# A change to a kernel

A Trainium2 kernel in Tile for eight cores. Each change is traced through the code before it is run; then its result is given, and at the end why.

## The inputs

From the reference program:

~~~python
kernel_name = 'mk_seq_postln_d1_jaxref_r4_94e149'
~~~

The reference program's inputs, by name, type and shape, before any split over the cores:

~~~text
L0_attn_x: bfloat16 [16, 1024, 256]
L0_attn_qW: bfloat16 [4, 64, 64]
L0_attn_qb: bfloat16 [4, 64]
L0_attn_kW: bfloat16 [4, 64, 64]
L0_attn_kb: bfloat16 [4, 64]
L0_attn_vW: bfloat16 [4, 64, 64]
L0_attn_vb: bfloat16 [4, 64]
L0_attn_oW: bfloat16 [4, 64, 64]
L0_attn_ob: bfloat16 [4, 64]
L0_attn_J: bfloat16 [256]
L0_ffn_router_w: bfloat16 [16, 256]
L0_ffn_correction_bias: bfloat16 [16]
L0_ffn_gate_w: bfloat16 [16, 256, 64]
L0_ffn_up_w: bfloat16 [16, 256, 64]
L0_ffn_down_w: bfloat16 [16, 64, 256]
L0_ffn_shared_gate_w: bfloat16 [512, 256]
L0_ffn_shared_up_w: bfloat16 [512, 256]
L0_ffn_shared_down_w: bfloat16 [256, 512]
~~~

## The kernel

This version passes the check below. Parts that the changes do not touch are left out, as marked.

~~~python
import math
import numpy as np
import ml_dtypes
import concourse.bass as bass
import concourse.tile as tile
from concourse import mybir
BF = mybir.dt.bfloat16
F32 = mybir.dt.float32
I32 = mybir.dt.int32
AF = mybir.ActivationFunctionType
OP = mybir.AluOpType
AX = mybir.AxisListType
T = 1024
NB = 2
D = 256
def input_shard_spec():
    return {"L0_attn_x": (("core_a", "core_b", "hbm"), None, None)}
def _constants():
    f = np.zeros((128, 128 * (1 + 8 + 8 + 16) + 128), np.float32)
    ident = np.eye(128, dtype=np.float32)
    ns = np.zeros((128, 8, 128), np.float32)
    rb = np.zeros((128, 8, 128), np.float32)
# ... lines 23 to 42 left out
MIX = [[0, 1, 2, 3], [5, 0, 3, 6], [6, 7, 0, 1], [7, 2, 5, 0]]
BSIGN = np.array([[1, 1, 1, 1], [-1, 1, -1, 1], [-1, 1, 1, -1], [-1, -1, 1, 1]], np.float32)
def kernel(tc: tile.TileContext, ins: dict, outs: list) -> None:
    nc = tc.nc
    I = {k.replace("L0_", ""): v for k, v in ins.items()}
# ... lines 48 to 54 left out
    with ExitStack() as es:
        P1 = es.enter_context(tc.sbuf_pool(name="p1", bufs=1))
        P2 = es.enter_context(tc.sbuf_pool(name="p2", bufs=2))
        PP = es.enter_context(tc.sbuf_pool(name="pp", bufs=16))
        PB = es.enter_context(tc.tile_pool(name="big", bufs=3, space=bass.MemoryType.PSUM))
        PM = es.enter_context(tc.tile_pool(name="misc", bufs=2, space=bass.MemoryType.PSUM))
        DR = es.enter_context(tc.tile_pool(name="dram", bufs=2, space=bass.MemoryType.DRAM))
        def big():
            return PB.tile([128, 2, 512], F32, name="big")
        def misc():
            return PM.tile([128, 512], F32, name="misc")
        xtok = P1.tile([128, NB, 8, D], BF, name="xtok")
        def load_x(b, hf, eng):
            eng.dma_start(
                out=xtok[:, b, 4 * hf : 4 * hf + 4, :],
                in_=x_in[b, 512 * hf : 512 * hf + 512, :].rearrange("(n p) c -> p n c", p=128),
            )
        wst = {}
        for m in ("k", "q", "v"):
            wst[m] = P1.tile([128, 8, 64], BF, name="wst_" + m)
        bst = P1.tile([4, 4, 64], BF, name="bst")
        sgn = P1.tile([4, 4], F32, name="sgn")
        const = P1.tile([128, cb_np.shape[1]], BF, name="const")
        identf = P1.tile([128, 128], F32, name="identf")
# ... lines 79 to 100 left out
        epsc = P1.tile([128, 1], F32, name="epsc")
# ... lines 102 to 104 left out
        NSEL = const[:, o_ : o_ + 1024].rearrange("p (i m) -> p i m", i=8)
        o_ += 1024
        RBC = const[:, o_ : o_ + 1024].rearrange("p (i m) -> p i m", i=8)
        o_ += 1024
        SSEL = const[:, o_ : o_ + 128].rearrange("p (g m) -> p g m", g=4)
        o_ += 128
        SBC = const[:, o_ : o_ + 2048].rearrange("p (q g m) -> p q g m", q=4, g=4)
        wq = P1.tile([128, 2, 4, 4, 32], BF, name="wq")
        wk = P1.tile([128, 2, 4, 4, 32], BF, name="wk")
        wv = P1.tile([128, 2, 4, 64], BF, name="wv")
        nc.gpsimd.memset(wk[:], 0.0)
        nc.gpsimd.memset(wq[:], 0.0)
        bl = P1.tile([4, 2, 4, 4, 32], BF, name="bl")
        nc.vector.memset(bl[:], 0.0)
        ones4 = P1.tile([4, 128], BF, name="ones4")
        nc.vector.memset(ones4[:], 1.0)
        V = [P1.tile([128, 8, 288], BF, name="V%d" % b) for b in range(NB)]
        def build(m, dst, engs):
            nc.vector.tensor_scalar_mul(wst[m][:, 4:8, :], wst[m][:, 0:4, :], -1.0)
            n = 0
            for ci in range(4):
                h0 = 64 * (ci % 2)
                kc = ci // 2
                for co in range(4):
                    src = wst[m][h0 : h0 + 64, MIX[ci][co], :]
                    if m != "v":
                        s = src.rearrange("p (g d) -> p g d", g=4)
                        d = dst[h0 : h0 + 64, kc, :, co, 0:16]
                    else:
                        s = src
                        d = dst[h0 : h0 + 64, kc, co, :]
                    e = engs[n % len(engs)]
                    n += 1
                    if e is nc.scalar:
                        e.copy(d, s)
                    else:
                        e.tensor_copy(d, s)
# ... lines 142 to 161 left out
        bcol = P1.tile([128, 8], F32, name="bcol")
        nc.vector.tensor_copy(bcol[:], pb_[:, 0:8])
        blr = P1.tile([4, 2, 4, 64], BF, name="blr")
# ... lines 165 to 170 left out
        brow = P1.tile([128, 2, 256], F32, name="brow")
        nc.vector.tensor_copy(brow[:], pr_[:].rearrange("p (m o) -> p m o", m=2))
        xT = [P1.tile([128, 2, T], BF, name="xT%d" % b) for b in range(NB)]
        KT = [P1.tile([128, 4, T], BF, name="KT%d" % b) for b in range(NB)]
        QT = [P1.tile([128, 4, T], BF, name="QT%d" % b) for b in range(NB)]
        def xpose(b, hf, head):
            t = misc()
            tb = t[:].bitcast(BF).rearrange("p (k n) -> p k n", k=2)
            for i in range(4):
                for kc in range(2):
                    nc.tensor.transpose(
                        tb[:, kc, 128 * i : 128 * i + 128],
                        xtok[:, b, 4 * hf + i, 128 * kc : 128 * kc + 128],
                        ident,
                    )
            nc.vector.tensor_copy(xT[b][:, :, 512 * hf : 512 * hf + 512], tb)
        class Norm:
            pass
        def combo(st, i):
            g = 2 * st.gp + i // 4
            return g, "kq"[(i // 2) % 2], i % 2
        def norm_begin(b, gp, head):
            st = Norm()
            st.b, st.gp, st.head = b, gp, head
            st.qb = P1.tile([128, 8, 512], BF, name="qb")
            st.sq = P1.tile([128, 8, 512], BF, name="sq")
            return st
        def norm_proj(st, pair):
            t = big()
            for h in range(2):
                g, m, blk = combo(st, 2 * pair + h)
                w = wk if m == "k" else wq
                for kc in range(2):
                    nc.tensor.matmul(
                        t[:, h, :],
                        lhsT=w[:, kc, g, :, :].rearrange("p c d -> p (c d)"),
                        rhs=xT[st.b][:, kc, 512 * blk : 512 * blk + 512],
                        start=(kc == 0),
                        stop=(kc == 1),
                    )
            g, m, blk = combo(st, 2 * pair)
            mi = 1 if m == "k" else 0
            col = bcol[:, 4 * mi + g : 4 * mi + g + 1]
            qv = st.qb[:, 2 * pair : 2 * pair + 2, :]
            sv = st.sq[:, 2 * pair : 2 * pair + 2, :]
            if st.head:
                nc.scalar.activation(qv, t[:], AF.Identity, bias=col)
                nc.vector.tensor_tensor(sv, qv, qv, op=OP.mult)
            else:
                nc.vector.tensor_scalar_add(qv, t[:], col)
                nc.gpsimd.tensor_tensor(sv, qv, qv, op=OP.mult)
        def newton(y, v, iters, pool, tag, last=None):
            sh = list(v.shape)
            vh = pool.tile(sh, F32, name=tag + "_vh")
            t = pool.tile(sh, F32, name=tag + "_t")
            nc.vector.tensor_scalar(
                y.bitcast(I32), v.bitcast(I32), -0.5, 1597463007.0, op0=OP.mult, op1=OP.add
            )
            nc.vector.tensor_scalar_mul(vh[:], v, -0.5)
            for k in range(iters):
                nc.vector.tensor_tensor(t[:], y, y, op=OP.mult)
                nc.vector.tensor_tensor(t[:], t[:], vh[:], op=OP.mult)
                dst = last if (last is not None and k == iters - 1) else y
                nc.vector.scalar_tensor_tensor(dst, t[:], 1.5, y, op0=OP.add, op1=OP.mult)
        def norm_sum(st):
            n2 = misc()
            for i in range(8):
                nc.tensor.matmul(n2[:], lhsT=NSEL[:, i, :], rhs=st.sq[:, i, :], start=(i == 0), stop=(i == 7))
            y = P1.tile([128, 512], F32, name="ny")
            st.r = P1.tile([128, 512], BF, name="nr")
            nc.scalar.activation(y[:], n2[:], AF.Ln, bias=epsc[:])
            nc.scalar.activation(st.r[:], y[:], AF.Exp, scale=-0.5)
        def norm_mul(st, pair):
            t = big()
            for h in range(2):
                i = 2 * pair + h
                nc.tensor.matmul(t[:, h, :], lhsT=RBC[:, i, :], rhs=st.r[:], start=True, stop=True)
            g, m, blk = combo(st, 2 * pair)
            dst = KT[st.b] if m == "k" else QT[st.b]
            nc.vector.tensor_tensor(
                dst[:, g, :],
                st.qb[:, 2 * pair : 2 * pair + 2, :].rearrange("p a n -> p (a n)"),
                t[:].rearrange("p a n -> p (a n)"),
                op=OP.mult,
            )
        def vproj(b, pr):
            t = misc()
            for h in range(2):
                st = 2 * pr + h
                for kc in range(2):
                    nc.tensor.matmul(
                        t[:, 256 * h : 256 * h + 256],
                        lhsT=xT[b][:, kc, 128 * st : 128 * st + 128],
                        rhs=wv[:, kc, :, :].rearrange("p c o -> p (c o)"),
                        start=(kc == 0),
                        stop=(kc == 1),
                    )
            for h in range(2):
                st = 2 * pr + h
                nc.vector.tensor_tensor(
                    V[b][:, st, 0:272].rearrange("p (h d) -> p h d", d=17)[:, :, 0:16],
                    t[:, 256 * h : 256 * h + 256].rearrange("p (h d) -> p h d", d=16),
                    brow[:, 0, :].rearrange("p (h d) -> p h d", d=16),
                    op=OP.add,
                )
        def norm_pieces(b, gp, head):
            ps = []
            box = {}
            def beg():
                box["s"] = norm_begin(b, gp, head)
                norm_proj(box["s"], 0)
            ps.append(beg)
            for pr in range(1, 4):
                ps.append(lambda pr=pr: norm_proj(box["s"], pr))
            ps.append(lambda: norm_sum(box["s"]))
            for pr in range(4):
                ps.append(lambda pr=pr: norm_mul(box["s"], pr))
            return ps
        def v_pieces(b):
            return [lambda pr=pr: vproj(b, pr) for pr in range(4)]
        xpose(0, 0, True)
        xpose(0, 1, True)
        for p in norm_pieces(0, 0, True):
            p()
        early = [lambda: build("v", wv, [nc.gpsimd])] + v_pieces(0) + norm_pieces(0, 1, False)
        def proj_b1():
            return (
                [lambda: xpose(1, 0, False), lambda: xpose(1, 1, False)]
                + norm_pieces(1, 0, False)
                + v_pieces(1)
                + norm_pieces(1, 1, False)
            )
        wo = P1.tile([128, 4, 256], BF, name="wo")
        wg = P1.tile([128, 2, 1536], BF, name="wg")
        wu = P1.tile([128, 2, 1536], BF, name="wu")
        wd = P1.tile([128, 12, 256], BF, name="wd")
        rw = P1.tile([128, 2, 16], F32, name="rw")
        cbias = P1.tile([128, 16], F32, name="cbias")
        def late_weights():
            ps = []
            def loads():
                nc.gpsimd.memset(wo[:], 0.0)
                ost = P1.tile([16, 4, 8, 64], BF, name="ost", tag="qb")
# ... lines 314 to 330 left out
            def p0():
                box["ost"] = loads()
                sst = P1.tile([128, 3, 4, 256], BF, name="sst", tag="sq")
# ... lines 334 to 343 left out
                rst = P1.tile([16, 256], BF, name="rst")
                nc.sync.dma_start(out=rst[:], in_=I["ffn_router_w"][:, :])
                cst = P1.tile([128, 16], BF, name="cst")
                nc.sync.dma_start(
                    out=cst[:], in_=I["ffn_correction_bias"][:].unsqueeze(0).partition_broadcast(128)
                    if False
                    else bass_bcast(I["ffn_correction_bias"], 128, 16)
                )
                box.update(sst=sst, rst=rst, cst=cst)
            ps.append(p0)
            def p1():
                ost = box["ost"]
                nc.gpsimd.tensor_scalar(ost[:, :, 4:8, :], ost[:, :, 0:4, :], -1.0, 0.0, op0=OP.mult, op1=OP.add)
                for ci in range(4):
                    for co in range(4):
                        nc.gpsimd.tensor_copy(
                            wo[32 * ci : 32 * ci + 16, :, 64 * co : 64 * co + 64], ost[:, :, MIX[ci][co], :]
                        )
                nc.gpsimd.tensor_copy(cbias[:], box["cst"][:])
            ps.append(p1)
            def tr(which, half):
                sst = box["sst"]
                t = misc()
                tb = t[:].bitcast(BF)
                if which < 2:
                    dst = (wg, wu)[which]
                    for kc in range(2):
                        for i in range(2):
                            n = 2 * half + i
                            nc.tensor.transpose(
                                tb[:, 256 * kc + 128 * i : 256 * kc + 128 * i + 128],
                                sst[:, which, n, 128 * kc : 128 * kc + 128],
                                ident,
                            )
                    nc.vector.tensor_copy(
                        dst[:, :, 1024 + 256 * half : 1024 + 256 * half + 256],
                        tb[:, 0:512].rearrange("p (k n) -> p k n", k=2),
                    )
                else:
                    src = sst[:, 2].rearrange("p a c -> p (a c)").rearrange("p (n s) -> p n s", n=2)
                    for i in range(2):
                        ch = 2 * half + i
                        for n in range(2):
                            nc.tensor.transpose(
                                tb[:, 256 * i + 128 * n : 256 * i + 128 * n + 128],
                                src[:, n, 128 * ch : 128 * ch + 128],
                                ident,
                            )
                    nc.vector.tensor_scalar_mul(
                        wd[:, 8 + 2 * half : 10 + 2 * half, :],
                        tb[:, 0:512].rearrange("p (k n) -> p k n", k=2),
                        0.5,
                    )
            for which in range(3):
                for half in range(2):
                    ps.append(lambda which=which, half=half: tr(which, half))
            def rt():
                t = misc()
                tb = t[:].bitcast(BF)
                for kc in range(2):
                    nc.tensor.transpose(
                        tb[:, 16 * kc : 16 * kc + 16], box["rst"][:, 128 * kc : 128 * kc + 128], ident[0:16, 0:16]
                    )
                nc.vector.tensor_copy(rw[:], tb[:, 0:32].rearrange("p (k e) -> p k e", k=2))
            ps.append(rt)
            return ps
        def bass_bcast(h, p, n):
            a = h[:]
            return bass.AP(tensor=a.tensor, offset=a.offset, ap=[[0, p], [1, n]])
        class Blk:
            pass
        def attn_units(b, t0, TB):
            nsc = 512 // TB
            U = 8 // nsc
            B = Blk()
            B.b, B.t0, B.TB = b, t0, TB
            B.P = {}
            B.O = P2.tile([128, 4, TB], BF, name="O")
            def unit(g, u):
                tl = [big(), big()]
                for s in range(nsc):
                    sc = nsc * u + s
                    for j in range(4):
                        nc.tensor.matmul(
                            tl[j // 2][:, j % 2, s * TB : (s + 1) * TB],
                            lhsT=KT[b][32 * j : 32 * j + 32, g, 128 * sc : 128 * sc + 128],
                            rhs=QT[b][32 * j : 32 * j + 32, g, t0 : t0 + TB],
                            start=True,
                            stop=True,
                        )
                for k in range(2):
                    p = PP.tile([128, 2, 512], BF, name="P")
                    nc.scalar.activation(p[:], tl[k][:], AF.Exp, scale=0.25)
                    B.P[(g, u, k)] = p
            def burst(g):
                av = misc()
                for sc in range(8):
                    u, s = sc // nsc, sc % nsc
                    for j in range(4):
                        h = 4 * j + g
                        nc.tensor.matmul(
                            av[32 * j : 32 * j + 32, 0:TB],
                            lhsT=V[b][:, sc, 17 * h : 17 * h + 32],
                            rhs=B.P[(g, u, j // 2)][:, j % 2, s * TB : (s + 1) * TB],
                            start=(sc == 0),
                            stop=(sc == 7),
                        )
                nc.vector.tensor_copy(B.O[:, g, :], av[:, 0:TB])
            B.units = [(g, u) for g in range(4) for u in range(U)]
            B.U = U
            B.unit, B.burst = unit, burst
            return B
        def post_pieces(B):
            b, t0, TB = B.b, B.t0, B.TB
            nq = TB // 128
            ps = []
            S = Blk()
            def sums():
# ... lines 462 to 471 left out
                S.rc = P2.tile([128, 128], BF, name="rc")
                with nc.allow_low_precision(reason="softmax denominators, used in bf16"):
                    nc.vector.reciprocal(S.rc[0 : 32 * nq, :], cs[0 : 32 * nq, 0:128])
                S.On = P1.tile([128, 4, TB], BF, name="On")
            ps.append(sums)
            def bc(g):
                t = misc()
                for q in range(nq):
                    nc.tensor.matmul(
                        t[:, 128 * q : 128 * q + 128],
                        lhsT=SBC[0 : 32 * nq, q, g, :],
                        rhs=S.rc[0 : 32 * nq, :],
                        start=True,
                        stop=True,
                    )
                nc.vector.tensor_tensor(S.On[:, g, :], B.O[:, g, :], t[:, 0:TB], op=OP.mult)
            for g in range(4):
                ps.append(lambda g=g: bc(g))
            def ln_stats(y, mv, i):
                st = P2.tile([128, 6], F32, name="bst6")
                nc.vector.bn_stats(st[:], y)
                nc.vector.bn_aggr(mv[:, i, :], st[:])
            def ln_rstd(mv, n, tag):
                v = P2.tile([128, n], F32, name=tag + "v")
                y = P2.tile([128, n], F32, name=tag + "y")
                nc.vector.tensor_scalar_add(v[:], mv[:, 0:n, 1], 1e-5)
                newton(y[:], v[:], 3, P2, tag)
                return y
            def oproj(pr):
                if pr == 0:
                    S.y = P1.tile([128, nq, 256], F32, name="y1")
                    S.mv = P2.tile([128, 4, 2], F32, name="mv1")
                n = min(2, nq)
                t = misc()
                for i in range(n):
                    tt = 2 * pr + i
                    xt = (t0 // 128) + tt
                    xb = P2.tile([128, 256], F32, name="xb")
                    nc.gpsimd.tensor_tensor(xb[:], xtok[:, b, xt, :], brow[:, 1, :], op=OP.add)
                    for g in range(4):
                        nc.tensor.matmul(
                            t[:, 256 * i : 256 * i + 256],
                            lhsT=S.On[:, g, 128 * tt : 128 * tt + 128],
                            rhs=wo[:, g, :],
                            start=(g == 0),
                            stop=(g == 3),
                        )
                    nc.vector.tensor_tensor(S.y[:, tt, :], t[:, 256 * i : 256 * i + 256], xb[:], op=OP.add)
                    ln_stats(S.y[:, tt, :], S.mv, tt)
            for pr in range(max(1, nq // 2)):
                ps.append(lambda pr=pr: oproj(pr))
            def ln1():
                S.x1 = P2.tile([128, nq, 256], F32, name="x1")
                r = ln_rstd(S.mv, nq, "l1")
                for tt in range(nq):
                    nc.vector.tensor_scalar(
                        S.x1[:, tt, :], S.y[:, tt, :], S.mv[:, tt, 0:1], r[:, tt : tt + 1],
                        op0=OP.subtract, op1=OP.mult,
                    )
            ps.append(ln1)
            FB = min(256, TB)
            for f in range(TB // FB):
                ps += ffn_pieces(S, b, t0 + f * FB, f * FB // 128, FB, ln_stats, ln_rstd)
            return ps
        blk_no = [0]
        def ffn_pieces(S, b, t0, tt0, FB, ln_stats, ln_rstd):
            nt = FB // 128
            nch = 512 // FB
            F = Blk()
            ps = []
            def xt():
                t = misc()
                for kc in range(2):
                    for i in range(nt):
                        nc.tensor.transpose(
                            t[:, FB * kc + 128 * i : FB * kc + 128 * i + 128],
                            S.x1[:, tt0 + i, 128 * kc : 128 * kc + 128],
                            identf[:],
                        )
                F.xb = P2.tile([128, 2, FB], BF, name="x1Tb")
                F.xf = P1.tile([128, 2, FB], F32, name="x1Tf")
                tv = t[:, 0 : 2 * FB].rearrange("p (k n) -> p k n", k=2)
                nc.vector.tensor_copy(F.xb[:], tv)
                nc.vector.tensor_copy(F.xf[:], tv)
                F.h = P2.tile([128, 12, FB], BF, name="h")
            ps.append(xt)
            def router():
                n = nt
                t = misc()
                for i in range(n):
                    for kc in range(2):
                        nc.tensor.matmul(
                            t[:, 16 * i : 16 * i + 16],
                            lhsT=F.xf[:, kc, 128 * i : 128 * i + 128],
                            rhs=rw[:, kc, :],
                            start=(kc == 0),
                            stop=(kc == 1),
                        )
                R = lambda nm, sh: P1.tile([128] + sh, F32, name="r_" + nm)
                G = nc.vector
                s = R("s", [n, 16])
                sb = R("sb", [n, 16])
                nc.scalar.activation(s[:].rearrange("p n e -> p (n e)"), t[:, 0 : 16 * n], AF.Exp, scale=-1.0)
                G.tensor_scalar_add(s[:], s[:], 1.0)
                G.reciprocal(s[:], s[:])
# ... lines 577 to 619 left out
                G.tensor_scalar_mul(ws[:], ws[:], 0.5)
                G.tensor_tensor(s[:], s[:], ws[:].unsqueeze(2).to_broadcast([128, n, 16]), op=OP.mult)
                t2 = misc()
                for i in range(n):
                    nc.tensor.transpose(t2[0:16, 128 * i : 128 * i + 128], s[:, i, :], identf[:])
                ct = P2.tile([16, FB], BF, name="ct")
                G.tensor_copy(ct[:], t2[0:16, 0:FB])
                cd = DR.tile([16, 256], BF, name="cd")
                nc.sync.dma_start(out=cd[:, 0:FB], in_=ct[:])
                F.cb = P1.tile([128, 8, FB], BF, name="cb")
                a = cd[:, 0:FB]
                for e1 in range(2):
                    nc.sync.dma_start(
                        out=F.cb[64 * e1 : 64 * e1 + 64, :, :],
                        in_=bass.AP(
                            tensor=a.tensor, offset=a.offset + 256 * e1, ap=[[0, 64], [512, 8], [1, FB]]
                        ),
                    )
            ps.append(router)
            def chunk(c0):
                t = big()
                for half, w in ((0, wg), (1, wu)):
                    for i in range(nch):
                        c = c0 + i
                        for kc in range(2):
                            nc.tensor.matmul(
                                t[:, half, FB * i : FB * i + FB],
                                lhsT=w[:, kc, 128 * c : 128 * c + 128],
                                rhs=F.xb[:, kc, :],
                                start=(kc == 0),
                                stop=(kc == 1),
                            )
                th = P2.tile([128, 512], F32, name="th")
                a = P2.tile([128, 512], F32, name="a")
                nc.scalar.activation(th[:], t[:, 0, :], AF.Tanh, scale=0.5)
                nc.vector.scalar_tensor_tensor(a[:], th[:], 1.0, t[:, 0, :], op0=OP.add, op1=OP.mult)
                hv = F.h[:, c0 : c0 + nch, :].rearrange("p c n -> p (c n)")
                nc.vector.tensor_tensor(hv, a[:], t[:, 1, :], op=OP.mult)
                if c0 < 8:
                    nc.gpsimd.tensor_tensor(
                        hv, hv, F.cb[:, c0 : c0 + nch, :].rearrange("p c n -> p (c n)"), op=OP.mult
                    )
            for c0 in list(range(8, 12, nch)) + list(range(0, 8, nch)):
                ps.append(lambda c0=c0: chunk(c0))
            def down():
                t = misc()
                F.y = P1.tile([128, 2, 256], F32, name="y2")
                F.mv = P2.tile([128, 2, 2], F32, name="mv2")
                order = list(range(8, 12)) + list(range(8))
                for i in range(nt):
                    for n, c in enumerate(order):
                        nc.tensor.matmul(
                            t[:, 256 * i : 256 * i + 256],
                            lhsT=F.h[:, c, 128 * i : 128 * i + 128],
                            rhs=wd[:, c, :],
                            start=(n == 0),
                            stop=(n == 11),
                        )
                    nc.vector.tensor_tensor(
                        F.y[:, i, :], t[:, 256 * i : 256 * i + 256], S.x1[:, tt0 + i, :], op=OP.add
                    )
                    ln_stats(F.y[:, i, :], F.mv, i)
            ps.append(down)
            def fin():
                r = ln_rstd(F.mv, nt, "l2")
                o = P2.tile([128, nt, 256], BF, name="o")
                for i in range(nt):
                    nc.vector.tensor_scalar(
                        o[:, i, :], F.y[:, i, :], F.mv[:, i, 0:1], r[:, i : i + 1],
                        op0=OP.subtract, op1=OP.mult,
                    )
                every = DR.tile([128, 8, nt * 256], BF, name="every")
                with tc.collective(replica_groups=[list(range(8))], shared_outs=[every[:]], sems=1) as cc:
                    (recv,) = cc.sems
                    inc = cc.remote_dma_broadcast_einops(
                        every[:], o[:].rearrange("p n c -> p (n c)"), remote_sem=recv, repeat="R p f -> S p R f"
                    )
                    cc.wait_inc(recv, 16, acquire=[every[:]])
                dst = out[:, :, :].rearrange("(r b) t c -> b r t c", b=2)[b]
                for i in range(nt):
                    nc.sync.dma_start(
                        out=dst[:, t0 + 128 * i : t0 + 128 * i + 128, :].rearrange("r p c -> p r c"),
                        in_=every[:].rearrange("p r (n c) -> p r n c", n=nt)[:, :, i, :],
                    )
            ps.append(fin)
            return ps
        tri = P1.tile([128, 4, 4], F32, name="tri")
        nc.gpsimd.memset(tri[:], 0.0)
        for i in range(1, 4):
            nc.gpsimd.memset(tri[:, i, 0:i], 1.0)
        blocks = [(b, t0, 256) for b in range(NB) for t0 in range(0, T, 256)]
        carry = None
        pend = early + late_weights()
        slow = proj_b1()
        for bi, (b, t0, TB) in enumerate(blocks):
            B = attn_units(b, t0, TB)
            n = len(B.units)
            for k, (g, u) in enumerate(B.units):
                B.unit(g, u)
                if u == min(1, B.U - 1):
                    if g > 0:
                        B.burst(g - 1)
                    elif carry is not None:
                        carry.burst(3)
                        pend = post_pieces(carry)
                        carry = None
                if carry is not None:
                    continue
                left = n - k - 1
                if bi == 0 and len(pend) > 7:
                    left = max(1, left - n // 2)
                for _ in range(math.ceil(len(pend) / max(1, left))):
                    if pend:
                        pend.pop(0)()
                if bi in (1, 2, 3) and slow:
                    for _ in range(math.ceil(len(slow) / max(1, (3 - bi) * n + n - k - 2))):
                        if slow:
                            slow.pop(0)()
            assert not pend and not (bi == 3 and slow)
            carry = B
        carry.burst(3)
        for p in pend + post_pieces(carry):
            p()
~~~

## The check

Each version is built for the chip and then run in the instruction-level simulator with its race detector on. The run must end, and the outputs must be finite and agree with the reference within bounds. A version can fail by a data race, a semaphore race, a deadlock, NaN or inf, wrong values, a read of memory that it has not written, or a refusal by the build. The simulator fills memory that was never written with NaN and refuses most reads of bytes that still belong to an earlier tile. Tile gives a tile its slot at its first write; tiles of one tag take their slots in the order in which the code first writes them, while other ready work may be reordered; a deadlock over slots is found when the kernel is built.

## Change 1, to the kernel above

~~~diff
--- before.py
+++ after.py
@@ -55,7 +55,7 @@
     with ExitStack() as es:
         P1 = es.enter_context(tc.sbuf_pool(name="p1", bufs=1))
         P2 = es.enter_context(tc.sbuf_pool(name="p2", bufs=2))
-        PP = es.enter_context(tc.sbuf_pool(name="pp", bufs=16))
+        PP = es.enter_context(tc.sbuf_pool(name="pp", bufs=17))
         PB = es.enter_context(tc.tile_pool(name="big", bufs=3, space=bass.MemoryType.PSUM))
         PM = es.enter_context(tc.tile_pool(name="misc", bufs=2, space=bass.MemoryType.PSUM))
         DR = es.enter_context(tc.tile_pool(name="dram", bufs=2, space=bass.MemoryType.DRAM))
@@ -195,29 +195,27 @@
             st.qb = P1.tile([128, 8, 512], BF, name="qb")
             st.sq = P1.tile([128, 8, 512], BF, name="sq")
             return st
-        def norm_proj(st, pair):
-            t = big()
-            for h in range(2):
-                g, m, blk = combo(st, 2 * pair + h)
-                w = wk if m == "k" else wq
-                for kc in range(2):
-                    nc.tensor.matmul(
-                        t[:, h, :],
-                        lhsT=w[:, kc, g, :, :].rearrange("p c d -> p (c d)"),
-                        rhs=xT[st.b][:, kc, 512 * blk : 512 * blk + 512],
-                        start=(kc == 0),
-                        stop=(kc == 1),
-                    )
-            g, m, blk = combo(st, 2 * pair)
+        def norm_proj(st, i):
+            t = big()[:, 0, :] if st.head else misc()[:]
+            g, m, blk = combo(st, i)
+            w = wk if m == "k" else wq
+            for kc in range(2):
+                nc.tensor.matmul(
+                    t,
+                    lhsT=w[:, kc, g, :, :].rearrange("p c d -> p (c d)"),
+                    rhs=xT[st.b][:, kc, 512 * blk : 512 * blk + 512],
+                    start=(kc == 0),
+                    stop=(kc == 1),
+                )
             mi = 1 if m == "k" else 0
             col = bcol[:, 4 * mi + g : 4 * mi + g + 1]
-            qv = st.qb[:, 2 * pair : 2 * pair + 2, :]
-            sv = st.sq[:, 2 * pair : 2 * pair + 2, :]
+            qv = st.qb[:, i, :]
+            sv = st.sq[:, i, :]
             if st.head:
-                nc.scalar.activation(qv, t[:], AF.Identity, bias=col)
+                nc.scalar.activation(qv, t, AF.Identity, bias=col)
                 nc.vector.tensor_tensor(sv, qv, qv, op=OP.mult)
             else:
-                nc.vector.tensor_scalar_add(qv, t[:], col)
+                nc.vector.tensor_scalar_add(qv, t, col)
                 nc.gpsimd.tensor_tensor(sv, qv, qv, op=OP.mult)
         def newton(y, v, iters, pool, tag, last=None):
             sh = list(v.shape)
@@ -236,23 +234,20 @@
             n2 = misc()
             for i in range(8):
                 nc.tensor.matmul(n2[:], lhsT=NSEL[:, i, :], rhs=st.sq[:, i, :], start=(i == 0), stop=(i == 7))
+            st.n2 = n2
+            if st.head:
+                norm_act(st)
+        def norm_act(st):
             y = P1.tile([128, 512], F32, name="ny")
             st.r = P1.tile([128, 512], BF, name="nr")
-            nc.scalar.activation(y[:], n2[:], AF.Ln, bias=epsc[:])
+            nc.scalar.activation(y[:], st.n2[:], AF.Ln, bias=epsc[:])
             nc.scalar.activation(st.r[:], y[:], AF.Exp, scale=-0.5)
-        def norm_mul(st, pair):
-            t = big()
-            for h in range(2):
-                i = 2 * pair + h
-                nc.tensor.matmul(t[:, h, :], lhsT=RBC[:, i, :], rhs=st.r[:], start=True, stop=True)
-            g, m, blk = combo(st, 2 * pair)
+        def norm_mul(st, i):
+            t = big()[:, 0, :] if st.head else misc()[:]
+            nc.tensor.matmul(t, lhsT=RBC[:, i, :], rhs=st.r[:], start=True, stop=True)
+            g, m, blk = combo(st, i)
             dst = KT[st.b] if m == "k" else QT[st.b]
-            nc.vector.tensor_tensor(
-                dst[:, g, :],
-                st.qb[:, 2 * pair : 2 * pair + 2, :].rearrange("p a n -> p (a n)"),
-                t[:].rearrange("p a n -> p (a n)"),
-                op=OP.mult,
-            )
+            nc.vector.tensor_tensor(dst[:, g, 512 * blk : 512 * blk + 512], st.qb[:, i, :], t, op=OP.mult)
         def vproj(b, pr):
             t = misc()
             for h in range(2):
@@ -279,23 +274,26 @@
             def beg():
                 box["s"] = norm_begin(b, gp, head)
                 norm_proj(box["s"], 0)
-            ps.append(beg)
-            for pr in range(1, 4):
-                ps.append(lambda pr=pr: norm_proj(box["s"], pr))
-            ps.append(lambda: norm_sum(box["s"]))
-            for pr in range(4):
-                ps.append(lambda pr=pr: norm_mul(box["s"], pr))
+            ps.append((beg, 0.53, 0))
+            for i in range(1, 8):
+                ps.append((lambda i=i: norm_proj(box["s"], i), 0.53, 0 if i < 7 else 2))
+            ps.append((lambda: norm_sum(box["s"]), 2.1, 1 if not head else 1))
+            if not head:
+                ps.append((lambda: norm_act(box["s"]), 0.0, 1))
+            for i in range(8):
+                ps.append((lambda i=i: norm_mul(box["s"], i), 0.27, 0))
             return ps
         def v_pieces(b):
-            return [lambda pr=pr: vproj(b, pr) for pr in range(4)]
+            return [(lambda pr=pr: vproj(b, pr), 0.53, 0) for pr in range(4)]
         xpose(0, 0, True)
         xpose(0, 1, True)
         for p in norm_pieces(0, 0, True):
-            p()
-        early = [lambda: build("v", wv, [nc.gpsimd])] + v_pieces(0) + norm_pieces(0, 1, False)
+            p[0]()
+        build("v", wv, [nc.gpsimd])
+        early = v_pieces(0) + norm_pieces(0, 1, False)
         def proj_b1():
             return (
-                [lambda: xpose(1, 0, False), lambda: xpose(1, 1, False)]
+                [(lambda: xpose(1, 0, False), 0.6, 0), (lambda: xpose(1, 1, False), 0.6, 1)]
                 + norm_pieces(1, 0, False)
                 + v_pieces(1)
                 + norm_pieces(1, 1, False)
@@ -304,7 +302,7 @@
         wg = P1.tile([128, 2, 1536], BF, name="wg")
         wu = P1.tile([128, 2, 1536], BF, name="wu")
         wd = P1.tile([128, 12, 256], BF, name="wd")
-        rw = P1.tile([128, 2, 16], F32, name="rw")
+        rw = P1.tile([128, 2, 16], BF, name="rw")
         cbias = P1.tile([128, 16], F32, name="cbias")
         def late_weights():
             ps = []
@@ -350,7 +348,7 @@
                     else bass_bcast(I["ffn_correction_bias"], 128, 16)
                 )
                 box.update(sst=sst, rst=rst, cst=cst)
-            ps.append(p0)
+            ps.append((p0, 0.0, 4))
             def p1():
                 ost = box["ost"]
                 nc.gpsimd.tensor_scalar(ost[:, :, 4:8, :], ost[:, :, 0:4, :], -1.0, 0.0, op0=OP.mult, op1=OP.add)
@@ -360,7 +358,7 @@
                             wo[32 * ci : 32 * ci + 16, :, 64 * co : 64 * co + 64], ost[:, :, MIX[ci][co], :]
                         )
                 nc.gpsimd.tensor_copy(cbias[:], box["cst"][:])
-            ps.append(p1)
+            ps.append((p1, 0.0, 0))
             def tr(which, half):
                 sst = box["sst"]
                 t = misc()
@@ -396,7 +394,7 @@
                     )
             for which in range(3):
                 for half in range(2):
-                    ps.append(lambda which=which, half=half: tr(which, half))
+                    ps.append((lambda which=which, half=half: tr(which, half), 0.35, 0))
             def rt():
                 t = misc()
                 tb = t[:].bitcast(BF)
@@ -405,7 +403,7 @@
                         tb[:, 16 * kc : 16 * kc + 16], box["rst"][:, 128 * kc : 128 * kc + 128], ident[0:16, 0:16]
                     )
                 nc.vector.tensor_copy(rw[:], tb[:, 0:32].rearrange("p (k e) -> p k e", k=2))
-            ps.append(rt)
+            ps.append((rt, 0.2, 0))
             return ps
         def bass_bcast(h, p, n):
             a = h[:]
@@ -419,7 +417,7 @@
             B.b, B.t0, B.TB = b, t0, TB
             B.P = {}
             B.O = P2.tile([128, 4, TB], BF, name="O")
-            def unit(g, u):
+            def scores(g, u):
                 tl = [big(), big()]
                 for s in range(nsc):
                     sc = nsc * u + s
@@ -431,6 +429,8 @@
                             start=True,
                             stop=True,
                         )
+                return tl
+            def exps(g, u, tl):
                 for k in range(2):
                     p = PP.tile([128, 2, 512], BF, name="P")
                     nc.scalar.activation(p[:], tl[k][:], AF.Exp, scale=0.25)
@@ -451,7 +451,7 @@
                 nc.vector.tensor_copy(B.O[:, g, :], av[:, 0:TB])
             B.units = [(g, u) for g in range(4) for u in range(U)]
             B.U = U
-            B.unit, B.burst = unit, burst
+            B.scores, B.exps, B.burst = scores, exps, burst
             return B
         def post_pieces(B):
             b, t0, TB = B.b, B.t0, B.TB
@@ -469,24 +469,31 @@
                             start=(g == 0),
                             stop=(g == 3),
                         )
-                S.rc = P2.tile([128, 128], BF, name="rc")
+                S.rc = rcs[B.no % 2]
                 with nc.allow_low_precision(reason="softmax denominators, used in bf16"):
                     nc.vector.reciprocal(S.rc[0 : 32 * nq, :], cs[0 : 32 * nq, 0:128])
                 S.On = P1.tile([128, 4, TB], BF, name="On")
-            ps.append(sums)
-            def bc(g):
+            ps.append((sums, 0.5, 1))
+            def bc(gs):
                 t = misc()
-                for q in range(nq):
-                    nc.tensor.matmul(
-                        t[:, 128 * q : 128 * q + 128],
-                        lhsT=SBC[0 : 32 * nq, q, g, :],
-                        rhs=S.rc[0 : 32 * nq, :],
-                        start=True,
-                        stop=True,
-                    )
-                nc.vector.tensor_tensor(S.On[:, g, :], B.O[:, g, :], t[:, 0:TB], op=OP.mult)
-            for g in range(4):
-                ps.append(lambda g=g: bc(g))
+                for n, g in enumerate(gs):
+                    for q in range(nq):
+                        nc.tensor.matmul(
+                            t[:, TB * n + 128 * q : TB * n + 128 * q + 128],
+                            lhsT=SBC[:, q, g, :],
+                            rhs=S.rc[:, :],
+                            start=True,
+                            stop=True,
+                        )
+                nc.vector.tensor_tensor(
+                    S.On[:, gs[0] : gs[-1] + 1, :],
+                    B.O[:, gs[0] : gs[-1] + 1, :],
+                    t[:, 0 : TB * len(gs)].rearrange("p (g n) -> p g n", g=len(gs)),
+                    op=OP.mult,
+                )
+            per = 512 // TB
+            for g0 in range(0, 4, per):
+                ps.append((lambda g0=g0: bc(list(range(g0, min(4, g0 + per)))), 0.3, 0 if g0 + per < 4 else 2))
             def ln_stats(y, mv, i):
                 st = P2.tile([128, 6], F32, name="bst6")
                 nc.vector.bn_stats(st[:], y)
@@ -519,7 +526,7 @@
                     nc.vector.tensor_tensor(S.y[:, tt, :], t[:, 256 * i : 256 * i + 256], xb[:], op=OP.add)
                     ln_stats(S.y[:, tt, :], S.mv, tt)
             for pr in range(max(1, nq // 2)):
-                ps.append(lambda pr=pr: oproj(pr))
+                ps.append((lambda pr=pr: oproj(pr), 1.05, 0))
             def ln1():
                 S.x1 = P2.tile([128, nq, 256], F32, name="x1")
                 r = ln_rstd(S.mv, nq, "l1")
@@ -528,7 +535,7 @@
                         S.x1[:, tt, :], S.y[:, tt, :], S.mv[:, tt, 0:1], r[:, tt : tt + 1],
                         op0=OP.subtract, op1=OP.mult,
                     )
-            ps.append(ln1)
+            ps.append((ln1, 0.0, 3))
             FB = min(256, TB)
             for f in range(TB // FB):
                 ps += ffn_pieces(S, b, t0 + f * FB, f * FB // 128, FB, ln_stats, ln_rstd)
@@ -549,27 +556,32 @@
                             identf[:],
                         )
                 F.xb = P2.tile([128, 2, FB], BF, name="x1Tb")
-                F.xf = P1.tile([128, 2, FB], F32, name="x1Tf")
+                F.xl = P1.tile([128, 2, FB], BF, name="x1Tl")
                 tv = t[:, 0 : 2 * FB].rearrange("p (k n) -> p k n", k=2)
                 nc.vector.tensor_copy(F.xb[:], tv)
-                nc.vector.tensor_copy(F.xf[:], tv)
+                nc.vector.tensor_tensor(F.xl[:], tv, F.xb[:], op=OP.subtract)
                 F.h = P2.tile([128, 12, FB], BF, name="h")
-            ps.append(xt)
+            ps.append((xt, 0.6, 2))
             def router():
                 n = nt
                 t = misc()
                 for i in range(n):
-                    for kc in range(2):
+                    for z in range(4):
                         nc.tensor.matmul(
                             t[:, 16 * i : 16 * i + 16],
-                            lhsT=F.xf[:, kc, 128 * i : 128 * i + 128],
-                            rhs=rw[:, kc, :],
-                            start=(kc == 0),
-                            stop=(kc == 1),
-                        )
+                            lhsT=(F.xb if z < 2 else F.xl)[:, z % 2, 128 * i : 128 * i + 128],
+                            rhs=rw[:, z % 2, :],
+                            start=(z == 0),
+                            stop=(z == 3),
+                        )
+                F.rt = t
+            def router_act():
+                n = nt
+                t = F.rt
                 R = lambda nm, sh: P1.tile([128] + sh, F32, name="r_" + nm)
                 G = nc.vector
-                s = R("s", [n, 16])
+                s = P2.tile([128, n, 16], F32, name="r_s")
+                F.s = s
                 sb = R("sb", [n, 16])
                 nc.scalar.activation(s[:].rearrange("p n e -> p (n e)"), t[:, 0 : 16 * n], AF.Exp, scale=-1.0)
                 G.tensor_scalar_add(s[:], s[:], 1.0)
@@ -619,6 +631,10 @@
                 G.reciprocal(ws[:], ws[:])
                 G.tensor_scalar_mul(ws[:], ws[:], 0.5)
                 G.tensor_tensor(s[:], s[:], ws[:].unsqueeze(2).to_broadcast([128, n, 16]), op=OP.mult)
+            def combine():
+                n = nt
+                s = F.s
+                G = nc.vector
                 t2 = misc()
                 for i in range(n):
                     nc.tensor.transpose(t2[0:16, 128 * i : 128 * i + 128], s[:, i, :], identf[:])
@@ -626,7 +642,7 @@
                 G.tensor_copy(ct[:], t2[0:16, 0:FB])
                 cd = DR.tile([16, 256], BF, name="cd")
                 nc.sync.dma_start(out=cd[:, 0:FB], in_=ct[:])
-                F.cb = P1.tile([128, 8, FB], BF, name="cb")
+                F.cb = P2.tile([128, 8, FB], BF, name="cb")
                 a = cd[:, 0:FB]
                 for e1 in range(2):
                     nc.sync.dma_start(
@@ -635,8 +651,7 @@
                             tensor=a.tensor, offset=a.offset + 256 * e1, ap=[[0, 64], [512, 8], [1, FB]]
                         ),
                     )
-            ps.append(router)
-            def chunk(c0):
+            def chunk_pe(c0):
                 t = big()
                 for half, w in ((0, wg), (1, wu)):
                     for i in range(nch):
@@ -649,37 +664,52 @@
                                 start=(kc == 0),
                                 stop=(kc == 1),
                             )
+                F.t = t
+            def chunk_act(c0):
+                t = F.t
                 th = P2.tile([128, 512], F32, name="th")
                 a = P2.tile([128, 512], F32, name="a")
                 nc.scalar.activation(th[:], t[:, 0, :], AF.Tanh, scale=0.5)
                 nc.vector.scalar_tensor_tensor(a[:], th[:], 1.0, t[:, 0, :], op0=OP.add, op1=OP.mult)
                 hv = F.h[:, c0 : c0 + nch, :].rearrange("p c n -> p (c n)")
                 nc.vector.tensor_tensor(hv, a[:], t[:, 1, :], op=OP.mult)
-                if c0 < 8:
-                    nc.gpsimd.tensor_tensor(
-                        hv, hv, F.cb[:, c0 : c0 + nch, :].rearrange("p c n -> p (c n)"), op=OP.mult
-                    )
-            for c0 in list(range(8, 12, nch)) + list(range(0, 8, nch)):
-                ps.append(lambda c0=c0: chunk(c0))
-            def down():
-                t = misc()
-                F.y = P1.tile([128, 2, 256], F32, name="y2")
-                F.mv = P2.tile([128, 2, 2], F32, name="mv2")
-                order = list(range(8, 12)) + list(range(8))
-                for i in range(nt):
-                    for n, c in enumerate(order):
-                        nc.tensor.matmul(
-                            t[:, 256 * i : 256 * i + 256],
-                            lhsT=F.h[:, c, 128 * i : 128 * i + 128],
-                            rhs=wd[:, c, :],
-                            start=(n == 0),
-                            stop=(n == 11),
-                        )
-                    nc.vector.tensor_tensor(
-                        F.y[:, i, :], t[:, 256 * i : 256 * i + 256], S.x1[:, tt0 + i, :], op=OP.add
-                    )
+            def scale(c0):
+                hv = F.h[:, c0 : c0 + nch, :].rearrange("p c n -> p (c n)")
+                nc.gpsimd.tensor_tensor(
+                    hv, hv, F.cb[:, c0 : c0 + nch, :].rearrange("p c n -> p (c n)"), op=OP.mult
+                )
+            order = list(range(8, 12, nch)) + list(range(0, 8, nch))
+            ps.append((router, 0.3, 1))
+            ps.append((router_act, 0.0, 0))
+            for n_, c0 in enumerate(order):
+                ps.append((lambda c0=c0: chunk_pe(c0), 1.15, 1))
+                ps.append((lambda c0=c0: chunk_act(c0), 0.0, 0))
+                if n_ == min(3, len(order) - 1):
+                    ps.append((combine, 0.3, 0))
+            for c0 in range(0, 8, nch):
+                ps.append((lambda c0=c0: scale(c0), 0.0, 0 if c0 + nch < 8 else 2))
+            def down(i, part):
+                if i == 0 and part == 0:
+                    F.y = P1.tile([128, 2, 256], F32, name="y2")
+                    F.mv = P2.tile([128, 2, 2], F32, name="mv2")
+                if part == 0:
+                    F.dt = misc()
+                t = F.dt
+                ch = list(range(8, 12)) + list(range(8))
+                for n in range(6 * part, 6 * part + 6):
+                    nc.tensor.matmul(
+                        t[:, 0:256],
+                        lhsT=F.h[:, ch[n], 128 * i : 128 * i + 128],
+                        rhs=wd[:, ch[n], :],
+                        start=(n == 0),
+                        stop=(n == 11),
+                    )
+                if part == 1:
+                    nc.vector.tensor_tensor(F.y[:, i, :], t[:, 0:256], S.x1[:, tt0 + i, :], op=OP.add)
                     ln_stats(F.y[:, i, :], F.mv, i)
-            ps.append(down)
+            for i in range(nt):
+                for part in range(2):
+                    ps.append((lambda i=i, part=part: down(i, part), 0.8, 0))
             def fin():
                 r = ln_rstd(F.mv, nt, "l2")
                 o = P2.tile([128, nt, 256], BF, name="o")
@@ -701,42 +731,68 @@
                         out=dst[:, t0 + 128 * i : t0 + 128 * i + 128, :].rearrange("r p c -> p r c"),
                         in_=every[:].rearrange("p r (n c) -> p r n c", n=nt)[:, :, i, :],
                     )
-            ps.append(fin)
+            ps.append((fin, 0.0, 0))
             return ps
+        rcs = [P1.tile([128, 128], BF, name="rc%d" % i) for i in range(2)]
+        for t_ in rcs:
+            nc.gpsimd.memset(t_[:], 1.0)
         tri = P1.tile([128, 4, 4], F32, name="tri")
         nc.gpsimd.memset(tri[:], 0.0)
         for i in range(1, 4):
             nc.gpsimd.memset(tri[:, i, 0:i], 1.0)
         blocks = [(b, t0, 256) for b in range(NB) for t0 in range(0, T, 256)]
-        carry = None
-        pend = early + late_weights()
-        slow = proj_b1()
-        for bi, (b, t0, TB) in enumerate(blocks):
+        steps = []
+        for no, (b, t0, TB) in enumerate(blocks):
             B = attn_units(b, t0, TB)
-            n = len(B.units)
-            for k, (g, u) in enumerate(B.units):
-                B.unit(g, u)
-                if u == min(1, B.U - 1):
-                    if g > 0:
-                        B.burst(g - 1)
-                    elif carry is not None:
-                        carry.burst(3)
-                        pend = post_pieces(carry)
-                        carry = None
-                if carry is not None:
-                    continue
-                left = n - k - 1
-                if bi == 0 and len(pend) > 7:
-                    left = max(1, left - n // 2)
-                for _ in range(math.ceil(len(pend) / max(1, left))):
-                    if pend:
-                        pend.pop(0)()
-                if bi in (1, 2, 3) and slow:
-                    for _ in range(math.ceil(len(slow) / max(1, (3 - bi) * n + n - k - 2))):
-                        if slow:
-                            slow.pop(0)()
-            assert not pend and not (bi == 3 and slow)
-            carry = B
-        carry.burst(3)
-        for p in pend + post_pieces(carry):
-            p()
+            B.no = no
+            steps += [(B, g, u) for (g, u) in B.units]
+        chains = [[0, early], [1, late_weights()], [0, []]]
+        slow = [8, proj_b1()]
+        bursts = []
+        slow_end = next(k for k, st in enumerate(steps) if st[0].b == 1) - 3
+        def run(now, budget):
+            for due, fn in list(bursts):
+                if now >= due:
+                    fn()
+                    budget -= 1.2
+                    bursts.remove((due, fn))
+            for ch in chains:
+                while ch[1] and ch[0] <= now and (ch[1][0][1] <= budget or budget >= 1.3):
+                    fn, cost, gap = ch[1].pop(0)
+                    fn()
+                    budget -= cost
+                    ch[0] = now + gap
+            while chains and not chains[0][1]:
+                chains.pop(0)
+            return budget
+        with tc.manual_schedule(engines={mybir.EngineType.PE, mybir.EngineType.Activation}):
+            nxt = steps[0][0].scores(*steps[0][1:])
+            for k, (B, g, u) in enumerate(steps):
+                cur = nxt
+                if k + 1 < len(steps):
+                    n = steps[k + 1]
+                    if n[2] == 0 and n[1] == 2 and n[0].no == 0:
+                        while early:
+                            early.pop(0)[0]()
+                    if n[0].b == 1 and steps[k][0].b == 0:
+                        while slow[1]:
+                            slow[1].pop(0)[0]()
+                    nxt = n[0].scores(*n[1:])
+                B.exps(g, u, cur)
+                if u == B.U - 1:
+                    def go(B=B, g=g):
+                        B.burst(g)
+                        if g == 3:
+                            chains.append([0, post_pieces(B)])
+                            chains[-1][0] = k + 1
+                    bursts.append((k + 2, go))
+                left = run(k, 1.35)
+                while slow[1] and slow[0] <= k and (left > 0.3 or len(slow[1]) > 1.5 * (slow_end - k)):
+                    fn, cost, gap = slow[1].pop(0)
+                    fn()
+                    left -= cost
+                    slow[0] = k + gap
+            k += 1
+            while bursts or any(c[1] for c in chains):
+                run(k, 100.0)
+                k += 1
~~~

### Trace

1. Hunks in order.
   - `PP` goes from 16 to 17 buffers.
   - `norm_proj` and `norm_mul` become one 512-column piece each, in half a `big` tile (head) or a `misc` tile.
   - `norm_sum` leaves `n2` in `misc`; `norm_act` reads it later.
   - Pieces become `(fn, cost, gap)` tuples, and `build("v", ...)` moves ahead of the loop.
   - `rw` becomes BF. The router uses `F.xb` plus the residue `F.xl`, four matmuls per group.
   - `unit` splits into `scores` and `exps`.
   - `rc` becomes two fixed tiles `rcs`, memset to 1.0, and `bc` handles several heads at once.
   - Router, chunk and down are split, with `F.rt` and `F.dt` held in `misc` and `F.t` in `big`; `cb` gets two buffers.
   - The driver becomes chains with budgets under `tc.manual_schedule(engines={PE, Activation})`.

2. Slots of `big` (3 tiles of two banks) for the scores. `scores(0)` takes two. At k=0 `scores(1)` takes the third and then needs one of the first two. The release comes from `exps(0)`, traced later but first on Activation among the loop's work, and it needs only `scores(0)`. The PE order does not block it. Closed.

3. P tiles. TB=256 gives nsc=2, U=4, so eight P tiles per g. `bursts.append((k + 2, go))` lets two more steps make four. Twelve are live before the burst, of 17. Closed.

4. `rcs`: `lhsT=SBC[:, q, g, :]` and `rhs=S.rc[:, :]` now read all 128 partitions, while the reciprocal writes only `0 : 32 * nq` = 64. `nc.gpsimd.memset(t_[:], 1.0)` supplies the other 64, and it is traced before any `post_pieces` runs. Whether the extra rows of SBC are zero lies in `_constants`, which is left out.

5. Router arithmetic. `rst` is BF, so a BF `rw` loses nothing when copied from a BF transpose. `F.xl` is x minus its BF rounding, so `F.xb` plus `F.xl` carries about 16 bits. The group `start=(z == 0)`, `stop=(z == 3)` completes for each i before the next begins. The later group's clear of the bank's bits does not harm the finished data, in line with the Trainium skill's PSUM page: `first_mm` clears bits, not bytes. No value fault here.

6. Space. The printed tiles include P 34816, KT and QT 32768, h 12288, qb and sq 16384, wg, wu and wd 18432, cb 8192, xtok 8192, th and a 8192, and const 8704. The total is close, but router tiles are left out, so no exact total can be formed. It stays a risk, not a finding.

7. Tags shared by early and late work. `norm_begin` makes `qb` and `sq` in P1 (bufs=1). `p0` makes `ost` with `tag="qb"` and `sst` with `tag="sq"`, also one slot each. Before the change, `pend = early + late_weights()` put all of early's norm ahead of `p0`. Now they are separate chains, `[0, early], [1, late_weights()]`. Which reaches its first write first?

8. By hand, early is four v pieces (0.53, gap 0), then `beg`, seven further projections, `norm_sum`, `norm_act` and eight muls.
   - run(0): v0 and v1 leave 0.29; late is due at 1.
   - run(1): v2 and v3 leave 0.29; `beg` at 0.53 does not fit. Late is due, and `p0` costs 0.0 <= 0.29, so `p0` runs. Late's next due step is 1+4=5.
   - run(2): `beg` (making the new `qb`, `sq`, piece 0) and piece 1.
   - run(3): pieces 2, 3. run(4): pieces 4, 5.
   
   So `sst` precedes the norm's `sq` in the order of the single `sq` slot. The DMA lines that fill `sst` are left out, but `p1`, `tr` and `rt` as printed only read, so its writes belong to `p0`.

9. What releases each slot? `ost` is read by `p1` on GpSimd, which is not manually ordered, so `qb` can still come free. `sst` is read by the transposes in `tr`: `sst[:, which, n, ...]` and `src[:, n, ...]`, all on PE. The norm's `sq` cannot be written before all six `tr` pieces have executed on PE.

10. When do the `tr` pieces enter the PE order?
   - run(5): the burst for g=0 (u=3 at k=3, due 5) leaves 1.35 - 1.2 = 0.15. Piece 6 does not fit. Late runs `p1` at 0.0; `tr` at 0.35 does not fit.
   - run(6): pieces 6 and 7 leave 0.29, and early's next due step is 8. `tr` at 0.35 > 0.29 does not fit.
   - k=7: the next step is steps[8], g=2, u=0, block 0. `while early: early.pop(0)[0]()` therefore emits `norm_sum`, `norm_act` and all muls before run(7).
   
   No `tr` has been traced by then.

11. `norm_sum` is `nc.tensor.matmul(n2[:], lhsT=NSEL[:, i, :], rhs=st.sq[:, i, :], ...)`. On PE it stands ahead of every `tr`, and `manual_schedule` names PE, so that order is fixed. The cycle:
   - `norm_sum` needs `st.sq` written by `nc.gpsimd.tensor_tensor(sv, ...)`;
   - that write needs the `sq` slot from `sst`;
   - the slot needs the `tr` transposes;
   - the transposes stand behind `norm_sum` on PE.

12. Can any line break the cycle? A second `sq` slot would, but `name="p1", bufs=1` gives one. Reordering PE would, but the manual schedule forbids it. Writing the norm's `sq` before `sst` would, but the tag's tiles are first written in code order, and `p0` came at step 1. GpSimd may reorder `p1` ahead of the stalled squares, which frees `qb` only. Nothing depends on timing: the budgets are Python numbers.

13. Other held tiles, briefly. `F.dt` and `n2` of the slow chain each hold a `misc` slot across steps, so two held at once with a burst needing a third is a further possible stall. It would come later than block 0. `F.t` across one step leaves two `big` slots for scores, which suffices.

14. Weighing. The `sq` cycle arises in block 0 with fixed numbers and is found when slots are assigned at build. The near-full SBUF could be refused instead, but that cannot be shown from the printed tiles. A deadlock over the `sq` slot is forecast.

Verdict before the run: it deadlocks (chance of passing: 5 in 100).

### Result

The version deadlocked.

~~~text
concourse.bass_interp.DeadlockException: Deadlock detected!
Tile xb_2098 (needed by I-2099, InstTensorTensor from kernel.py::517) is waiting for a slot of tag 'xb' (without tag= or offset=, a tile's tag is its name) of pool 'p2' (bufs=2); all of that tag's slots are held by xb_1157, xb_1167.
Tile sq_458 (needed by I-463, InstTensorTensor from kernel.py::219) is waiting for a slot of tag 'sq' (without tag= or offset=, a tile's tag is its name) of pool 'p1' (bufs=1); all of that tag's slots are held by sst_435.
If the tiles on a line above must be live at the same time, raise bufs= for their tag or give some of them another tag.
Core 0, ins I-608, InstMatmult from kernel.py::236 deadlocked waiting for instruction I-463, InstTensorTensor from kernel.py::219 to complete in instruction I-608
Core 0, ins I-609, InstMatmult from kernel.py::236 deadlocked waiting for instruction I-468, InstTensorTensor from kernel.py::219 to complete in instruction I-609
Core 0, ins I-609, InstMatmult from kernel.py::236 deadlocked waiting for instruction I-608, InstMatmult from kernel.py::236 to start in instruction I-609
Core 0, ins I-610, InstMatmult from kernel.py::236 deadlocked waiting for instruction I-609, InstMatmult from kernel.py::236 to start in instruction I-610
Core 0, ins I-613, InstMatmult from kernel.py::236 deadlocked waiting for instruction I-516, InstTensorTensor from 
~~~

## Trying a fix

Steps 7 to 12 found this: `sq_458`, wanted by I-463, waits for the one slot held by `sst_435`, and matmul I-608 waits for I-463 ahead of the `tr` transposes. Starting the late chain at 8, after the forced `early` flush at k=7, restores the order.

~~~diff
--- before.py
+++ after.py
@@ -747,5 +747,5 @@
             B.no = no
             steps += [(B, g, u) for (g, u) in B.units]
-        chains = [[0, early], [1, late_weights()], [0, []]]
+        chains = [[0, early], [8, late_weights()], [0, []]]
         slow = [8, proj_b1()]
         bursts = []
~~~

`p0` now follows every use of early's `qb` and `sq`. By hand, `p0` runs at k=8, slow's `beg` at 10, and all `tr` and `rt` pieces by 14, before slow's `norm_sum`, so no reversed cycle arises there. The `xb` line should be a consequence of the stalled PE. No buffer is added. The nearly full SBUF, the left-out `SBC` rows and held `misc` tiles remain risks. Chance of passing: 76 in 100.

The patched version passed the check.

The pass confirms that moving the late chain's start from 1 to 8 cures the `sq` deadlock; the patched version was not run on a chip. The writes of `ost` and `sst` now follow early's norm in their slots, as in the first kernel. The forecast's k=10 and k=14 are hand counts that the run does not print. The first pieces of `slow = [8, proj_b1()]` are traced before the `tr` pieces. Only budgets keep its `norm_sum` behind them, so a guard before that `norm_sum` would make the order explicit.

## Why change 1 failed

The rule that decides the case comes from Tile's slot order: the tiles of a one-slot tag take the slot in the order in which the code first writes them. Under a fixed PE order, every PE reader of the earlier holder must therefore be traced before PE work that needs the later one. The first kernel was protected by one list, `early + late_weights()`, popped in order, with `slow` held back until block 1.

On a chip. The build stops while the instructions are being ordered, so no program exists and nothing reaches a chip.

The trace in hindsight. Step 10 decided it, with steps 7, 8 and 11: the budget recount puts `sst` before early's `sq` in the slot and `norm_sum` before `tr` on PE.

Step 8 inferred that `p0` writes `sst`, since its load lines are left out; the message bears that out. Step 4 rested on the left-out `_constants`, and step 6 on a total that could not be formed. The patched version keeps those tiles and operands, so its pass settles both for the simulator. Step 13's possible `misc` stall did not occur in the patched version, and the `xb` wait went away with the `sq` cycle.

To carry over. When one ordered work list is split into separately timed chains and an engine's order is fixed, check each tag shared across chains. Replay the budgets and see that the uses on that engine which release a slot are traced before any work on it that needs the data of the tile waiting for that slot.
